# A change to a kernel

A Trainium2 kernel in raw Bass. Each change is traced through the code before it is run; then its result is given, and at the end why.

## The inputs

From the reference program:

~~~python
kernel_name = 'mk_seq_postln_d1_jaxref_r8_22b81a'
_drawn_inputs = setup_inputs
def setup_inputs(seed: int=0):
    np.random.seed(seed)
    _w = jnp.asarray
    def _L0_attn_setup():
        import jax, jax.numpy as jnp
        import numpy as np
        DIM = 512
        N_HEADS = 32
        N_KV_HEADS = 8
        HEAD_DIM = DIM // N_HEADS
        N_REP = N_HEADS // N_KV_HEADS
        ROPE_BASE = 500000.0
        B, S = (2, 256)
        def _rope_cos_sin(seq_len, head_dim):
            inv_freq = 1.0 / ROPE_BASE ** (jnp.arange(0, head_dim, 2, dtype=jnp.float32) / head_dim)
            t = jnp.arange(seq_len, dtype=jnp.float32)
            freqs = jnp.outer(t, inv_freq)
            return (jnp.cos(freqs), jnp.sin(freqs))
        def _apply_rope(x, cos, sin):
            half = x.shape[-1] // 2
            x1, x2 = (x[..., :half], x[..., half:])
            return jnp.concatenate([x1 * cos - x2 * sin, x2 * cos + x1 * sin], axis=-1)
        key = jax.random.key(seed)
        k1, k2, k3 = jax.random.split(key, 3)
        x = jax.random.normal(k1, (B, S, DIM), dtype=jnp.float32)
        qkv_out = (N_HEADS + 2 * N_KV_HEADS) * HEAD_DIM
        w_qkv = jax.random.normal(k2, (qkv_out, DIM), dtype=jnp.float32) * DIM ** (-0.5)
        w_o = jax.random.normal(k3, (DIM, DIM), dtype=jnp.float32) * DIM ** (-0.5)
        return {'x': x, 'w_qkv': w_qkv, 'w_o': w_o}
    _L0_attn_in = _L0_attn_setup()
    def _L0_ffn_setup():
        import jax, jax.numpy as jnp
        import numpy as np
        B, S, D, O, E, R = (4, 256, 512, 512, 8, 16)
        SCALING = 32.0 / 16.0
        MAX_THRESHOLD = 0.125
        key = jax.random.key(seed)
        ks = jax.random.split(key, 8)
        return {'x': jax.random.normal(ks[0], (B, S, D), jnp.float32), 'W_base': jax.random.normal(ks[1], (O, D), jnp.float32) * (1.0 / np.sqrt(D)), 'b_base': jax.random.normal(ks[2], (O,), jnp.float32) * 0.02, 'W_gate': jax.random.normal(ks[3], (E, D), jnp.float32) * (1.0 / np.sqrt(D)), 'W_thr': jax.random.normal(ks[4], (D,), jnp.float32) * (1.0 / np.sqrt(D)), 'b_thr': jax.random.normal(ks[5], (1,), jnp.float32) * 0.02, 'A_w': jax.random.normal(ks[6], (E, R, D), jnp.float32) * (1.0 / np.sqrt(D)), 'B_w': jax.random.normal(ks[7], (E, O, R), jnp.float32) * (1.0 / np.sqrt(R))}
    _L0_ffn_in = _L0_ffn_setup()
    _d = {'L0_attn_x': _L0_attn_in['x'], 'L0_attn_w_qkv': _L0_attn_in['w_qkv'], 'L0_attn_w_o': _L0_attn_in['w_o'], 'L0_ffn_W_base': _L0_ffn_in['W_base'], 'L0_ffn_b_base': _L0_ffn_in['b_base'], 'L0_ffn_W_gate': _L0_ffn_in['W_gate'], 'L0_ffn_W_thr': _L0_ffn_in['W_thr'], 'L0_ffn_b_thr': _L0_ffn_in['b_thr'], 'L0_ffn_A_w': _L0_ffn_in['A_w'], 'L0_ffn_B_w': _L0_ffn_in['B_w']}
    _x0 = _d['L0_attn_x']
    _d['L0_attn_x'] = jax.random.normal(jax.random.fold_in(jax.random.key(seed), 1), (4, 256, 512), dtype=_x0.dtype)
    del _x0
    return _d
def setup_inputs(seed=0):
    import zlib
    import numpy as np
    out = dict(_drawn_inputs(seed))
    spreads = {}
    factors = {'L0_ffn_b_base': 5.53}
    for name, (base, spread) in spreads.items():
        noise = np.random.default_rng([zlib.crc32(name.encode()), seed]).standard_normal(out[name].shape)
        drawn = base * np.exp(spread * noise) if base else spread * noise
        out[name] = jnp.asarray(drawn.astype(out[name].dtype))
    for name, factor in factors.items():
        out[name] = (out[name] * factor).astype(out[name].dtype)
    return out
~~~

## The kernel

This version passes the check below. Parts that the changes do not touch are left out, as marked.

~~~python
from contextlib import ExitStack
import math
import concourse.bass as bass
from concourse import mybir
F32 = mybir.dt.float32
F32R = mybir.dt.float32r
BF16 = mybir.dt.bfloat16
F16 = mybir.dt.float16
ALU = mybir.AluOpType
ACT = mybir.ActivationFunctionType
AX = mybir.AxisListType
P = 128
B, S, D = 4, 256, 512
NT = S // P
KC = D // P
G, R, DH = 8, 4, 16
H = G * R
QK = (R + 1) * P
QKV = QK + G * DH
E, LR = 8, 16
AG = E * LR + E + 2
EPS = 1e-5
SCALING = 2.0
MAX_THRESHOLD = 0.125
SCALE = 1.0 / math.sqrt(DH)
LIFT = math.log(1024.0) / SCALE
Q_PARTS = (0, 1, 0, 1, 2, 0)
K_PARTS = (0, 0, 1, 1, 0, 2)
ROWS = 16 * len(Q_PARTS)
VC = 3 * DH + 1
UNITS = B * G
# ... lines 32 to 39 stand in the diff
        def sb(name, shape, dt):
            return ctx.enter_context(nc.sbuf_tensor(name, shape, dt))
        def sem(name):
            return ctx.enter_context(nc.semaphore(name))
        raw = sb("raw", [P, 3, QKV], F32)
        wq_hi, wq_lo = (sb(n, [P, KC, QKV], F32R) for n in ("wq_hi", "wq_lo"))
        wo_hi, wo_lo = (sb(n, [P, KC, D], F32R) for n in ("wo_hi", "wo_lo"))
        wb_hi, wb_lo = (sb(n, [P, KC, D], F32R) for n in ("wb_hi", "wb_lo"))
        ag_hi, ag_lo = (sb(n, [P, KC, AG], F32R) for n in ("ag_hi", "ag_lo"))
        bw_hi, bw_lo = (sb(n, [P, D], F32R) for n in ("bw_hi", "bw_lo"))
        xT_raw = sb("xT_raw", [P, KC, S], F32)
        xT_hi, xT_lo = (sb(n, [P, KC, S], F32R) for n in ("xT_hi", "xT_lo"))
# ... lines 52 to 57 left out
        k_aug = [sb(f"k_aug{i}", [ROWS + 2, G, S], BF16) for i in range(2)]
        v_aug = sb("v_aug", [P, V_RING, NT, G, VC], BF16)
        v_rest = sb("v_rest", [P, NT, G, DH], F32)
        neg_max = sb("neg_max", [P, 2, NT, 4 * R], F32)
        m_part = [sb(f"m_part{i}", [NT * 4 * R, P], BF16) for i in range(2)]
        prob = sb("prob", [P, 2, PCOLS], F32)
# ... lines 64 to 67 left out
        attn = sb("attn", [P, NT, D], F32)
        aT_hi, aT_lo = (sb(n, [P, NT, KC, P], F32R) for n in ("aT_hi", "aT_lo"))
        s_buf = sb("s_buf", [P, NT, D], F32)
        y_buf = sb("y_buf", [P, NT, D], F32)
        stats = sb("stats", [P, NT, 6], F32)
# ... lines 73 to 78 stand in the diff
        gate_c = sb("gate_c", [P, 2, NT], F32)
        gate_r = sb("gate_r", [P, 2, NT], F32)
        gate_t = sb("gate_t", [P, NT], F32)
        gate_w = sb("gate_w", [P, NT, E], F32)
        w_sum = sb("w_sum", [P, NT], F32)
        w_inv = sb("w_inv", [P, NT], F32)
        h_w = sb("h_w", [P, NT, E * LR], F32)
        hT_hi, hT_lo = (sb(n, [P, NT, P], F32R) for n in ("hT_hi", "hT_lo"))
        ident = sb("ident", [P, P], F32)
        ident_b = sb("ident_b", [P, P], BF16)
        mask_b = sb("mask_b", [P, P], BF16)
        b_row = sb("b_row", [P, D], F32)
        b_thr = sb("b_thr", [P, 1], F32)
        tables = sb("tables", [P, 2, S], F32)
        half = sb("half", [P, NT], F32)
        score = [ctx.enter_context(nc.psum_tensor(f"score{i}", [P, 512], F32)) for i in range(2)]
        st_a = ctx.enter_context(nc.psum_tensor("st_a", [P, 1024], F32))
# ... lines 96 to 102 stand in the diff
        raw_lo = sem("raw_lo")
        xT_in, x_in, small_in = sem("xT_in"), sem("x_in"), sem("small_in")
        xT_hi_done, xT_lo_done = sem("xT_hi_done"), sem("xT_lo_done")
        consts, ones = sem("consts"), sem("ones")
        acc_full, acc_free = sem("acc_full"), sem("acc_free")
        turn_full, turn_free = sem("turn_full"), sem("turn_free")
# ... lines 109 to 113 left out
        score_full, score_free = sem("score_full"), sem("score_free")
        st_full, exp_done, masked, p1_done = sem("st_full"), sem("exp_done"), sem("masked"), sem("p1_done")
        p2_dve, p2_pool = sem("p2_dve"), sem("p2_pool")
        pv_done, o_evac, o_scaled = sem("pv_done"), sem("o_evac"), sem("o_scaled")
        turn_hi = sem("turn_hi")
        stat_done, rstd_done, ln_done, yb_done = sem("stat_done"), sem("rstd_done"), sem("ln_done"), sem("yb_done")
# ... lines 120 to 152 stand in the diff
        chunks += [(ag, KC * AG, ag_hi[:, :, :].rearrange("p k n -> p (k n)"),
                    ag_lo[:, :, :].rearrange("p k n -> p (k n)"), 1.0)]
        chunks += [(bw, D, bw_hi[:, :], bw_lo[:, :], SCALING)]
        chunk_step = {n: 1 + (n - KC) for n in range(KC, len(chunks))}
        block = ctx.enter_context(nc.Block())
        @block.sync
        def _(sp):
# ... lines 160 to 180 left out
            def fill_max(b, half_):
                n = 2 * b + half_
                sp.wait_ge(turn_free, nth(("max", b, half_), TURN) + 1)
                for c in range(2):
                    for t in range(NT):
                        sp.dma_start(q_aug[b % 2][ROWS + c:ROWS + c + 1, 4 * R * half_:4 * R * (half_ + 1), t * P:(t + 1) * P],
                                     m_part[c][t * 4 * R:(t + 1) * 4 * R, :]).then_inc(max_in[n % 2], 16)
            load_xT(0)
            for n in range(3):
                load_chunk(n)
            sp.dma_start(tables[:, :, :], tab).then_inc(small_in, 16)
            sp.dma_start(b_row[:, :], bbase).then_inc(small_in, 16)
# ... lines 193 to 204 stand in the diff
                            sp.wait_ge(acc_free, nth(("wo", b - 1, 1), ACC) + 1)
                        sp.dma_start(x_tok[:, :, :], x[b]).then_inc(x_in, 16)
                for kind, b, t in tasks(j):
                    if kind == "split":
# ... lines 209 to 217 left out
        def _(pe):
            def take(task, kinds, full, free):
                n = nth(task, kinds)
                if n:
                    pe.wait_ge(free, n)
            def three(dst, a_hi, a_lo, b_hi, b_lo, first, last):
# ... lines 224 to 286 stand in the diff
                pe.wait_ge(p1_done, u + 1)
                pe.wait_ge(p2_dve, u + 1)
                pe.wait_ge(p2_pool, u + 1)
# ... lines 290 to 296 left out
                for t in range(NT):
                    for r in range(R):
                        dst = o_view[:, R * t + r, :]
                        at = [(r * S + t * P, 0)] + ([(R * S + r * P, 1)] if t else [])
                        for c, kb in at:
                            for pp in (p1, p2):
                                last = pe.matmul(dst, pp[:, i, c:c + P], v[kb], start=(kb == 0 and pp is p1),
                                                 stop=((c, kb) == at[-1] and pp is p2))
                last.then_inc(pv_done, 1)
# ... lines 306 to 362 stand in the diff
            def high(n):
                act.wait_ge(raw_in[n % 3], 16 * (n // 3 + 1))
                _, cols, hi, _, scale = chunks[n]
                act.activation(hi, raw[:, n % 3, 0:cols], ACT.Copy, scale=scale).then_inc(raw_hi, 1)
# ... lines 367 to 371 left out
            def qkv(b, i):
                act.wait_ge(acc_full, nth(("qkv", b, i), ACC) + 1)
                n = 3 * b + i
                if n:
                    act.wait_ge(rope_done, n)
                w = 2 * S if i < 2 else S
                act.activation(swapped[0:64, 0:w], acc[64:128, 0:w], ACT.Copy).then_inc(swap_done, 1)
                act.activation(swapped[64:128, 0:w], acc[0:64, 0:w], ACT.Copy).then_inc(swap_done, 1)
                if i == 2:
                    if b >= V_RING:
                        act.wait_ge(pv_done, G * (b - V_RING + 1))
                    v = v_aug[:, b % V_RING, :, :, :]
                    src = acc[:, S:2 * S].rearrange("p (t g d) -> p t g d", t=NT, g=G)
# ... lines 385 to 399 stand in the diff
                if u >= 2:
                    act.wait_ge(pv_done, u - 1)
                act.activation(p1[:, i, :], prob[:, i, :], ACT.Copy).then_inc(p1_done, 1)
            def turned(task):
                kind, b, t = task
                act.wait_ge(turn_full, nth(task, TURN) + 1)
                if kind == "attnT" and b:
# ... lines 407 to 425 stand in the diff
                    act.wait_ge(consts, 4)
                for t in range(NT):
                    act.activation(gate_e[:, t, :], h_raw[:, t, E * LR:E * LR + E], ACT.Exp, bias=neg_top[:, t:t + 1],
                                   accum_out=gate_c[:, 0, t:t + 1]).then_inc(gate_act, 1)
                act.activation(gate_c[:, 1, :], h_raw[:, :, AG - 2], ACT.Exp, scale=-1.0,
                               bias=b_thr[:, 0:1]).then_inc(gate_act, 1)
# ... lines 432 to 436 left out
            def split_second(b):
                act.wait_ge(rest_done, b + 1)
                act.activation(part[1][:, :, :], qk[:, :, :], ACT.Copy).then_inc(part_done, 1)
            x_high(0)
            for n in range(KC):
                high(n)
            for i in range(3):
# ... lines 444 to 459 stand in the diff
                    if kind == "qkv":
                        qkv(b, t)
# ... lines 462 to 471 stand in the diff
                        gate(b)
        @block.vector
        def _(dve):
            links = [0]
            def link(ins):
                links[0] += 1
                ins.then_inc(dve_chain, 1)
                dve.wait_ge(dve_chain, links[0])
# ... lines 480 to 488 left out
            def qkv(b, i):
# ... lines 490 to 502 left out
                if i == 2:
                    ins = dve.tensor_tensor(v_rest[:, :, :, :],
                                            acc[:, S:2 * S].rearrange("p (t g d) -> p t g d", t=NT, g=G),
                                            v_aug[:, b % V_RING, :, :, 0:DH], ALU.subtract)
                    ins.then_inc(v_step, 1)
# ... lines 508 to 531 stand in the diff
            def second_part(u):
                i = u % 2
                dve.wait_ge(p1_done, u + 1)
                c = slice(0, R * S)
                dve.tensor_tensor(p2[:, i, c], prob[:, i, c], p1[:, i, c], ALU.subtract).then_inc(p2_dve, 1)
            def gather(u):
                i = u % 2
                dve.wait_ge(pv_done, u + 1)
                if u >= 2:
                    dve.wait_ge(o_scaled, u - 1)
                dve.tensor_reduce(o_sum[:, i, :, :], o_view[:, :, 0:3 * DH].rearrange("p n (c d) -> p n d c", c=3),
                                  AX.X, ALU.add).then_inc(o_evac, 1)
                dve.reciprocal(o_inv[:, i, :], o_view[:, :, 3 * DH]).then_inc(o_evac, 1)
            def turned(task):
# ... lines 546 to 555 stand in the diff
                dve.wait_ge(acc_full, nth(task, ACC) + 1)
                if kind == "wo":
                    dve.wait_ge(x_in, 16 * (b + 1))
# ... lines 559 to 561 left out
                else:
                    dve.wait_ge(yb_done, NT * b + t + 1)
                    res, dst = s_buf[:, t, :], y_buf[:, t, :]
                dve.tensor_tensor(dst, acc[:, :], res, ALU.add).then_inc(acc_free, 1)
# ... lines 566 to 591 stand in the diff
                if b:
                    dve.wait_ge(turn_full, nth(("hT", b - 1, NT - 1), TURN) + 1)
                for t in range(NT):
                    ins = dve.tensor_tensor(h_w[:, t, :].rearrange("p (e r) -> p e r", e=E),
# ... lines 596 to 601 stand in the diff
            x_low(0)
            for n in range(KC):
# ... lines 604 to 638 stand in the diff
            def link(ins):
                links[0] += 1
                ins.then_inc(pool_chain, 1)
                pool.wait_ge(pool_chain, links[0])
# ... lines 643 to 653 left out
            def qkv(b, i):
                n = 3 * b + i
                tiles = 2 if i < 2 else 1
                w = tiles * S
                pool.wait_ge(swap_done, 2 * n + 2)
                sin = tables[:, 1:2, :].broadcast_to([P, tiles, S])
                swap = swapped[:, 0:w].rearrange("p (i t) -> p i t", i=tiles)
                link(pool.tensor_tensor(swap, swap, sin, ALU.mult))
                pool.wait_ge(acc_free, nth(("qkv", b, i), ACC) + 1)
                if b and i == 0:
                    pool.wait_ge(part_done, 3 * b)
                pool.tensor_tensor(qk[:, 2 * i:2 * i + tiles, :].rearrange("p i t -> p (i t)"), roped_cos[:, 0:w],
                                   swapped[:, 0:w], ALU.add).then_inc(rope_done, 1)
                if i == 2:
                    pool.wait_ge(v_step, 4 * b + 3)
                    pool.tensor_tensor(v_aug[:, b % V_RING, :, :, 2 * DH:3 * DH], v_rest[:, :, :, :],
                                       v_aug[:, b % V_RING, :, :, DH:2 * DH], ALU.subtract).then_inc(v_step, 1)
# ... lines 671 to 688 left out
            def scale(u):
                b, g = divmod(u, G)
                i = u % 2
                pool.wait_ge(o_evac, 2 * u + 2)
                if b and g == 0:
                    pool.wait_ge(turn_full, nth(("attnT", b - 1, NT - 1), TURN) + 1)
                dst = attn[:, :, g * R * DH:(g + 1) * R * DH].rearrange("p t (r d) -> p t r d", r=R)
                src = o_sum[:, i, :, :].rearrange("p (t r) d -> p t r d", t=NT)
                inv = o_inv[:, i, :].rearrange("p (t r) -> p t r", t=NT).unsqueeze(3).broadcast_to([P, NT, R, DH])
                pool.tensor_tensor(dst, src, inv, ALU.mult).then_inc(o_scaled, 1)
# ... lines 699 to 710 stand in the diff
                    mask(j - LAG_ST)
                for task in tasks(j):
                    kind, b, t = task
                    if kind == "qkv":
# ... lines 715 to 717 left out
                    if kind == "wo":
                        inverse_deviation(4 * b + t, t)
                    if kind == "ffn":
                        inverse_deviation(4 * b + 2 + t, t)
# ... lines 722 to 729 stand in the diff
    import concourse.bacc as bacc
    from concourse.bass_utils import run_bass_kernel_spmd
    x = np.asarray(L0_attn_x)
    half_, freq, group = np.meshgrid(np.arange(2), np.arange(DH // 2), np.arange(G), indexing="ij")
# ... lines 734 to 769 left out
~~~

## The check

Each version is built for the chip and then run in the instruction-level simulator with its race detector on. The run must end, and the outputs must be finite and agree with the reference within bounds. A version can fail by a data race, a semaphore race, a deadlock, NaN or inf, wrong values, a read of memory that it has not written, or a refusal by the build. The simulator fills memory that was never written with NaN and refuses most reads of bytes that still belong to an earlier tile.

## Change 1, to the kernel above

~~~diff
--- before.py
+++ after.py
@@ -32,8 +32,8 @@
 PCOLS = R * S + R * P
 MASKED = -1e37
 V_RING = 3
-LAG_ST, LAG_SPLIT, LAG_PV = 6, 7, 8
-STEPS = UNITS + 2 * G
+LAG_ST, LAG_SPLIT, LAG_PV, LAG_GATHER = 6, 7, 8, 9
+STEPS = UNITS + 2 * G + 1
 def build(nc, xT, x, wqkv, wo, wb, ag, bw, bbase, bthr, tab, out):
     ctx = ExitStack()
     with ctx:
@@ -73,6 +73,7 @@
         mean_var = sb("mean_var", [P, NT, 2], F32)
         var_eps = sb("var_eps", [P, NT], F32)
         rstd = sb("rstd", [P, NT], F32)
+        shift = sb("shift", [P, NT], F32)
         h_raw = sb("h_raw", [P, NT, AG], F32)
         neg_top = sb("neg_top", [P, NT], F32)
         gate_e = sb("gate_e", [P, NT, E], F32)
@@ -96,7 +97,7 @@
         st_b = ctx.enter_context(nc.psum_tensor("st_b", [P, 512], F32))
         o_ps = ctx.enter_context(nc.psum_tensor("o_ps", [P, 512], F32))
         acc = ctx.enter_context(nc.psum_tensor("acc", [P, 512], F32))
-        turn = ctx.enter_context(nc.psum_tensor("turn", [P, 512], F32))
+        turn_ps = ctx.enter_context(nc.psum_tensor("turn", [P, 512], F32))
         o_view = o_ps[:, 0:NT * R * VC].rearrange("p (n c) -> p n c", c=VC)
         raw_in = [sem(f"raw_in{i}") for i in range(3)]
         raw_hi = sem("raw_hi")
@@ -120,33 +121,39 @@
         gate_act, gate_dve, hw_done = sem("gate_act"), sem("gate_dve"), sem("hw_done")
         dve_chain, pool_chain = sem("dve_chain"), sem("pool_chain")
         stored = [sem(f"stored{i}") for i in range(NT)]
+        ACC, TURN = ("qkv", "wo", "adapt", "ffn"), ("max", "attnT", "yT", "hT")
         def tasks(j):
             todo = []
             if j % 4 == 0 and 0 < j <= UNITS:
                 todo.append(("max", (j - 1) // G, (j // 4 - 1) % 2))
             for b in range(B):
                 first = G * (b - 1)
-                if b and j in (first + 2, first + 3, first + 4):
-                    todo.append(("qkv", b, j - first - 2))
-                if b and j == first + 5:
-                    todo.append(("split", b, 0))
+                if b:
+                    todo += {
+                        first + (b == 1): [("qkv", b, 0)],
+                        first + 3: [("qkv", b, 1)],
+                        first + 5: [("qkv", b, 2)],
+                        first + 6: [("split", b, 0)],
+                    }.get(j, [])
                 t0 = G * b + 16
                 todo += {
                     t0: [("attnT", b, 0), ("attnT", b, 1)],
                     t0 + 1: [("wo", b, 0)],
                     t0 + 2: [("norm1", b, 0), ("wo", b, 1)],
                     t0 + 3: [("norm1", b, 1), ("yT", b, 0), ("yT", b, 1)],
-                    t0 + 4: [("adapt", b, 0), ("adapt", b, 1)],
-                    t0 + 5: [("gate", b, 0), ("hT", b, 0), ("hT", b, 1)],
-                    t0 + 6: [("ffn", b, 0)],
-                    t0 + 7: [("norm2", b, 0), ("ffn", b, 1), ("norm2", b, 1)],
+                    t0 + 4: [("adapt", b, 0)],
+                    t0 + 5: [("gate", b, 0)],
+                    t0 + 6: [("hT", b, 0), ("hT", b, 1), ("ffn", b, 0)],
+                    t0 + 7: [("norm2", b, 0), ("ffn", b, 1)],
+                    t0 + 8: [("norm2", b, 1)],
                 }.get(j, [])
             return todo
+        def turns(j):
+            return [t for t in tasks(j) if t[0] in TURN]
         prologue = [("qkv", 0, 0), ("qkv", 0, 1), ("qkv", 0, 2), ("split", 0, 0)]
-        order = prologue + [t for j in range(STEPS + 8) for t in tasks(j)]
+        order = prologue + [t for j in range(STEPS) for t in tasks(j)]
         def nth(task, kinds):
             return sum(t[0] in kinds for t in order[:order.index(task)])
-        ACC, TURN = ("qkv", "wo", "adapt", "ffn"), ("max", "attnT", "yT", "hT")
         chunks = [(wqkv[:, k, :], QKV, wq_hi[:, k, :], wq_lo[:, k, :], 1.0) for k in range(KC)]
         chunks += [(wo[:, k, :], D, wo_hi[:, k, :], wo_lo[:, k, :], 1.0) for k in range(KC)]
         chunks += [(wb[:, k, :], D, wb_hi[:, k, :], wb_lo[:, k, :], 1.0) for k in range(KC)]
@@ -193,12 +200,12 @@
             sp.dma_start(b_thr[:, :], bthr).then_inc(small_in, 16)
             load_chunk(3)
             fill_aug(0)
-            for j in range(STEPS + 8):
+            for j in range(STEPS):
                 for n in chunk_step:
                     if chunk_step[n] == j + 1:
                         load_chunk(n)
                 for b in range(B):
-                    if j == G * (b - 1) and b:
+                    if b and j == max(G * (b - 1) - 3, 0):
                         load_xT(b)
                     if j == G * b + 14:
                         if b:
@@ -224,63 +231,88 @@
                 pe.matmul(dst, a_hi, b_hi, start=first, stop=False)
                 pe.matmul(dst, a_hi, b_lo, start=False, stop=False)
                 return pe.matmul(dst, a_lo, b_hi, start=False, stop=last)
-            def qkv(b, i):
-                take(("qkv", b, i), ACC, acc_full, acc_free)
-                pe.wait_ge(xT_hi_done, b + 1)
-                pe.wait_ge(xT_lo_done, b + 1)
-                for tile in ((2 * i, 2 * i + 1) if i < 2 else (R,)):
-                    dst = acc[:, (tile % 2) * S:(tile % 2 + 1) * S] if i < 2 else acc[:, 0:S]
-                    for k in range(KC):
-                        if b == 0 and i == 0 and tile == 0:
-                            pe.wait_ge(raw_hi, k + 1)
-                            pe.wait_ge(raw_lo, k + 1)
-                        c = slice(tile * P, (tile + 1) * P)
-                        last = three(dst, wq_hi[:, k, c], wq_lo[:, k, c], xT_hi[:, k, :], xT_lo[:, k, :],
-                                     k == 0, k == KC - 1)
-                if i == 2:
-                    for t in range(NT):
+            def dense_quarter(task, q):
+                kind, b, t = task
+                if q == 0:
+                    take(task, ACC, acc_full, acc_free)
+                if kind == "qkv":
+                    if q == 0 and t == 0:
+                        pe.wait_ge(xT_hi_done, b + 1)
+                        pe.wait_ge(xT_lo_done, b + 1)
+                    if t < 2:
+                        tile, ks, dst = 2 * t + q // 2, (2 * (q % 2), 2 * (q % 2) + 1), acc[:, (q // 2) * S:(q // 2 + 1) * S]
+                    elif q < 2:
+                        tile, ks, dst = R, (2 * q, 2 * q + 1), acc[:, 0:S]
+                    if t < 2 or q < 2:
+                        for k in ks:
+                            if b == 0 and t == 0 and q < 2:
+                                pe.wait_ge(raw_hi, k + 1)
+                                pe.wait_ge(raw_lo, k + 1)
+                            c = slice(tile * P, (tile + 1) * P)
+                            last = three(dst, wq_hi[:, k, c], wq_lo[:, k, c], xT_hi[:, k, :], xT_lo[:, k, :],
+                                         k == 0, k == KC - 1)
+                    else:
                         for k in range(KC):
-                            c = slice(t * P, (t + 1) * P)
-                            last = three(acc[:, S + t * P:S + (t + 1) * P], xT_hi[:, k, c], xT_lo[:, k, c],
+                            c = slice((q - 2) * P, (q - 1) * P)
+                            last = three(acc[:, S + (q - 2) * P:S + (q - 1) * P], xT_hi[:, k, c], xT_lo[:, k, c],
                                          wq_hi[:, k, QK:QKV], wq_lo[:, k, QK:QKV], k == 0, k == KC - 1)
-                last.then_inc(acc_full, 1)
-            def scores(u):
+                elif kind == "adapt":
+                    tt = q // 2
+                    pe.wait_ge(turn_free, nth(("yT", b, tt), TURN) + 1)
+                    for k in (2 * (q % 2), 2 * (q % 2) + 1):
+                        if b == 0 and q == 0:
+                            pe.wait_ge(raw_lo, 3 * KC + 1)
+                        last = three(acc[:, tt * S:tt * S + AG], aT_hi[:, tt, k, :], aT_lo[:, tt, k, :],
+                                     ag_hi[:, k, :], ag_lo[:, k, :], k == 0, k == KC - 1)
+                else:
+                    if q == 0:
+                        pe.wait_ge(turn_free, nth(("attnT" if kind == "wo" else "yT", b, t), TURN) + 1)
+                        if b == 0 and t == 0:
+                            pe.wait_ge(raw_lo, 2 * KC if kind == "wo" else 3 * KC + 2)
+                    hi, lo = (wo_hi, wo_lo) if kind == "wo" else (wb_hi, wb_lo)
+                    last = three(acc[:, :], aT_hi[:, t, q, :], aT_lo[:, t, q, :], hi[:, q, :], lo[:, q, :],
+                                 q == 0, q == KC - 1 and kind == "wo")
+                    if kind == "ffn" and q == KC - 1:
+                        pe.wait_ge(turn_free, nth(("hT", b, t), TURN) + 1)
+                        last = three(acc[:, :], hT_hi[:, t, :], hT_lo[:, t, :], bw_hi[:, :], bw_lo[:, :], False, True)
+                if q == 3:
+                    last.then_inc(acc_full, 1)
+            def scores(u, n):
                 b, g = divmod(u, G)
-                if g == 0:
+                if g == 0 and n == 0:
                     pe.wait_ge(aug_in[b % 2], 16 * 12 * (b // 2 + 1))
                     if b == 0:
                         pe.wait_ge(consts, 3)
                 q, k = q_aug[b % 2], k_aug[b % 2]
-                for n, (t, heads) in enumerate(((0, (0, 1, 2, 3)), (1, (0, 1)), (1, (2, 3)))):
-                    use = 3 * u + n
-                    if use >= 2:
-                        pe.wait_ge(score_free, use - 1)
-                    width = (t + 1) * P
-                    for i, r in enumerate(heads):
-                        pe.matmul(score[use % 2][:, i * width:(i + 1) * width],
-                                  q[0:ROWS, R * g + r, t * P:(t + 1) * P], k[0:ROWS, g, 0:width],
-                                  start=True, stop=False)
-                        last = pe.matmul(score[use % 2][:, (i + 1) * width - P:(i + 1) * width],
-                                         ident_b[:, :], mask_b[:, :], start=False, stop=True)
-                    last.then_inc(score_full, 1)
-            def scores_t(u):
+                t, heads = ((0, (0, 1, 2, 3)), (1, (0, 1)), (1, (2, 3)))[n]
+                use = 3 * u + n
+                if use >= 2:
+                    pe.wait_ge(score_free, use - 1)
+                width = (t + 1) * P
+                for i, r in enumerate(heads):
+                    pe.matmul(score[use % 2][:, i * width:(i + 1) * width],
+                              q[0:ROWS, R * g + r, t * P:(t + 1) * P], k[0:ROWS, g, 0:width],
+                              start=True, stop=False)
+                    last = pe.matmul(score[use % 2][:, (i + 1) * width - P:(i + 1) * width],
+                                     ident_b[:, :], mask_b[:, :], start=False, stop=True)
+                last.then_inc(score_full, 1)
+            def scores_t(u, late):
                 b, g = divmod(u, G)
-                if g % 4 == 0:
+                if g % 4 == 0 and not late:
                     n = 2 * b + g // 4
                     pe.wait_ge(max_in[n % 2], 64 * (n // 2 + 1))
                 if u == 0:
                     pe.wait_ge(ones, 2)
                 if u:
-                    pe.wait_ge(exp_done, 2 * u - 1)
+                    pe.wait_ge(exp_done, 2 * u if late else 2 * u - 1)
                 q, k = q_aug[b % 2], k_aug[b % 2]
-                for i in range(2):
-                    last = pe.matmul(st_a[:, i * 512:(i + 1) * 512], k[:, g, 0:P],
-                                     q[:, R * g + 2 * i:R * g + 2 * i + 2, :], start=True, stop=True)
+                if late:
+                    last = pe.matmul(st_b[:, :], k[:, g, P:S], q[:, R * g:R * g + R, P:S], start=True, stop=True)
+                else:
+                    for i in range(2):
+                        last = pe.matmul(st_a[:, i * 512:(i + 1) * 512], k[:, g, 0:P],
+                                         q[:, R * g + 2 * i:R * g + 2 * i + 2, :], start=True, stop=True)
                 last.then_inc(st_full, 1)
-                if u:
-                    pe.wait_ge(exp_done, 2 * u)
-                pe.matmul(st_b[:, :], k[:, g, P:S], q[:, R * g:R * g + R, P:S],
-                          start=True, stop=True).then_inc(st_full, 1)
             def values(u):
                 b, g = divmod(u, G)
                 i = u % 2
@@ -306,57 +338,56 @@
             def max_turn(b, half_):
                 take(("max", b, half_), TURN, turn_full, turn_free)
                 pe.wait_ge(score_free, 3 * 4 * (2 * b + half_ + 1))
-                pe.transpose(turn[0:NT * 4 * R, 0:P], neg_max[:, half_, :, :].rearrange("p t h -> p (t h)"),
+                pe.transpose(turn_ps[0:NT * 4 * R, 0:P], neg_max[:, half_, :, :].rearrange("p t h -> p (t h)"),
                              ident[:, :]).then_inc(turn_full, 1)
             def turn_rows(task, src, ready, count):
                 take(task, TURN, turn_full, turn_free)
                 pe.wait_ge(ready, count)
                 for k in range(KC):
-                    last = pe.transpose(turn[:, k * P:(k + 1) * P], src[:, k * P:(k + 1) * P], ident[:, :])
+                    last = pe.transpose(turn_ps[:, k * P:(k + 1) * P], src[:, k * P:(k + 1) * P], ident[:, :])
                 last.then_inc(turn_full, 1)
-            def dense(task, hi, lo, extra=False):
-                _, b, t = task
-                take(task, ACC, acc_full, acc_free)
-                pe.wait_ge(turn_free, nth(("attnT" if task[0] == "wo" else "yT", b, t), TURN) + 1)
-                if b == 0 and t == 0:
-                    pe.wait_ge(raw_lo, {"wo": 8, "adapt": 13, "ffn": 14}[task[0]])
-                    pe.wait_ge(raw_hi, {"wo": 8, "adapt": 13, "ffn": 14}[task[0]])
-                n = hi.shape[2]
-                for k in range(KC):
-                    last = three(acc[:, 0:n], aT_hi[:, t, k, :], aT_lo[:, t, k, :], hi[:, k, :], lo[:, k, :],
-                                 k == 0, k == KC - 1 and not extra)
-                if extra:
-                    pe.wait_ge(turn_free, nth(("hT", b, t), TURN) + 1)
-                    last = three(acc[:, :], hT_hi[:, t, :], hT_lo[:, t, :], bw_hi[:, :], bw_lo[:, :], False, True)
-                last.then_inc(acc_full, 1)
+            def turn(j, n):
+                if n >= len(turns(j)):
+                    return
+                task = turns(j)[n]
+                kind, b, t = task
+                if kind == "max":
+                    max_turn(b, t)
+                if kind == "attnT":
+                    turn_rows(task, attn[:, t, :], o_scaled, G * (b + 1))
+                if kind == "yT":
+                    turn_rows(task, y_buf[:, t, :], ln_done, 4 * b + t + 1)
+                if kind == "hT":
+                    take(task, TURN, turn_full, turn_free)
+                    pe.wait_ge(hw_done, b + 1)
+                    pe.transpose(turn_ps[:, 0:P], h_w[:, t, :], ident[:, :]).then_inc(turn_full, 1)
+            def dense(j, q):
+                for task in tasks(j):
+                    if task[0] in ACC:
+                        dense_quarter(task, q)
             for i in range(3):
-                qkv(0, i)
-            for j in range(STEPS + 8):
-                if j < UNITS:
-                    scores(j)
-                if 0 <= j - LAG_ST < UNITS:
-                    scores_t(j - LAG_ST)
-                for task in tasks(j):
-                    kind, b, t = task
-                    if kind == "qkv":
-                        qkv(b, t)
-                    if kind == "max":
-                        max_turn(b, t)
-                    if kind == "attnT":
-                        turn_rows(task, attn[:, t, :], o_scaled, G * (b + 1))
-                    if kind == "yT":
-                        turn_rows(task, y_buf[:, t, :], ln_done, 4 * b + t + 1)
-                    if kind == "hT":
-                        take(task, TURN, turn_full, turn_free)
-                        pe.wait_ge(hw_done, b + 1)
-                        pe.transpose(turn[:, 0:P], h_w[:, t, :], ident[:, :]).then_inc(turn_full, 1)
-                    if kind == "wo":
-                        dense(task, wo_hi, wo_lo)
-                    if kind == "adapt":
-                        dense(task, ag_hi, ag_lo)
-                    if kind == "ffn":
-                        dense(task, wb_hi, wb_lo, extra=True)
-                if 0 <= j - LAG_PV < UNITS:
+                for q in range(4):
+                    dense_quarter(("qkv", 0, i), q)
+            for j in range(STEPS):
+                first, second, third = j < UNITS, 0 <= j - LAG_ST < UNITS, 0 <= j - LAG_PV < UNITS
+                if first:
+                    scores(j, 0)
+                dense(j, 0)
+                turn(j, 0)
+                if first:
+                    scores(j, 1)
+                dense(j, 1)
+                if second:
+                    scores_t(j - LAG_ST, False)
+                turn(j, 1)
+                dense(j, 2)
+                if first:
+                    scores(j, 2)
+                turn(j, 2)
+                dense(j, 3)
+                if second:
+                    scores_t(j - LAG_ST, True)
+                if third:
                     values(j - LAG_PV)
         @block.scalar
         def _(act):
@@ -385,15 +416,17 @@
                     act.activation(v[:, :, :, 0:DH], src, ACT.Copy).then_inc(v_step, 1)
                     act.wait_ge(v_step, 4 * b + 2)
                     act.activation(v[:, :, :, DH:2 * DH], v_rest[:, :, :, :], ACT.Copy).then_inc(v_step, 1)
-            def exps(u):
+            def exps(u, late):
                 i = u % 2
-                if u >= 2:
-                    act.wait_ge(p2_dve, u - 1)
-                    act.wait_ge(p2_pool, u - 1)
-                act.wait_ge(st_full, 2 * u + 1)
-                act.activation(prob[:, i, 0:R * S], st_a[:, :], ACT.Exp, scale=SCALE).then_inc(exp_done, 1)
-                act.wait_ge(st_full, 2 * u + 2)
-                act.activation(prob[:, i, R * S:PCOLS], st_b[:, :], ACT.Exp, scale=SCALE).then_inc(exp_done, 1)
+                if not late:
+                    if u >= 2:
+                        act.wait_ge(p2_dve, u - 1)
+                        act.wait_ge(p2_pool, u - 1)
+                    act.wait_ge(st_full, 2 * u + 1)
+                    act.activation(prob[:, i, 0:R * S], st_a[:, :], ACT.Exp, scale=SCALE).then_inc(exp_done, 1)
+                else:
+                    act.wait_ge(st_full, 2 * u + 2)
+                    act.activation(prob[:, i, R * S:PCOLS], st_b[:, :], ACT.Exp, scale=SCALE).then_inc(exp_done, 1)
             def first_part(u):
                 i = u % 2
                 act.wait_ge(masked, 2 * u + 2)
@@ -407,19 +440,31 @@
                     act.wait_ge(acc_full, nth(("ffn", b - 1, t), ACC) + 1)
                 if kind == "yT":
                     act.wait_ge(acc_full, nth(("wo", b, t), ACC) + 1)
-                act.activation(aT_hi[:, t, :, :].rearrange("p k q -> p (k q)"), turn[:, :], ACT.Copy).then_inc(turn_hi, 1)
+                act.activation(aT_hi[:, t, :, :].rearrange("p k q -> p (k q)"), turn_ps[:, :], ACT.Copy).then_inc(turn_hi, 1)
             def h_turned(task):
                 kind, b, t = task
                 act.wait_ge(turn_full, nth(task, TURN) + 1)
                 if b:
                     act.wait_ge(acc_full, nth(("ffn", b - 1, t), ACC) + 1)
-                act.activation(hT_hi[:, t, :], turn[:, 0:P], ACT.Copy).then_inc(turn_hi, 1)
+                act.activation(hT_hi[:, t, :], turn_ps[:, 0:P], ACT.Copy).then_inc(turn_hi, 1)
             def adapt(task):
                 kind, b, t = task
                 act.wait_ge(acc_full, nth(task, ACC) + 1)
                 if b:
                     act.wait_ge(hw_done, b)
-                act.activation(h_raw[:, t, :], acc[:, 0:AG], ACT.Copy).then_inc(acc_free, 1)
+                act.activation(h_raw[:, :, :], acc[:, :].rearrange("p (t n) -> p t n", t=NT)[:, :, 0:AG],
+                               ACT.Copy).then_inc(acc_free, 1)
+            def normalize(n, src, dst, t):
+                act.wait_ge(rstd_done, n + 1)
+                act.activation(dst, src, ACT.Identity, bias=shift[:, t:t + 1],
+                               scale=rstd[:, t:t + 1]).then_inc(ln_done, 1)
+            def turn(j, n):
+                if n < len(turns(j)):
+                    task = turns(j)[n]
+                    if task[0] in ("attnT", "yT"):
+                        turned(task)
+                    if task[0] == "hT":
+                        h_turned(task)
             def gate(b):
                 act.wait_ge(gate_dve, b + 1)
                 if b == 0:
@@ -444,16 +489,26 @@
                 qkv(0, i)
             split_first(0)
             split_second(0)
-            for j in range(STEPS + 8):
+            for j in range(STEPS):
+                for kind, b, t in tasks(j):
+                    if kind == "norm1":
+                        normalize(4 * b + t, s_buf[:, t, :], y_buf[:, t, :], t)
+                    if kind == "norm2":
+                        normalize(4 * b + 2 + t, y_buf[:, t, :], s_buf[:, t, :], t)
                 if 0 <= j - LAG_SPLIT < UNITS:
                     first_part(j - LAG_SPLIT)
+                turn(j, 0)
                 if 0 <= j - LAG_ST < UNITS:
-                    exps(j - LAG_ST)
+                    exps(j - LAG_ST, False)
+                turn(j, 1)
+                turn(j, 2)
+                if 0 <= j - LAG_ST < UNITS:
+                    exps(j - LAG_ST, True)
                 for n in chunk_step:
                     if chunk_step[n] == j:
                         high(n)
                 for b in range(1, B):
-                    if j == G * (b - 1) + 1:
+                    if j == G * (b - 1) - 1 or (b == 1 and j == 0):
                         x_high(b)
                 for task in tasks(j):
                     kind, b, t = task
@@ -462,10 +517,6 @@
                     if kind == "split":
                         split_first(b)
                         split_second(b)
-                    if kind in ("attnT", "yT"):
-                        turned(task)
-                    if kind == "hT":
-                        h_turned(task)
                     if kind == "adapt":
                         adapt(task)
                     if kind == "gate":
@@ -508,24 +559,24 @@
                     dve.wait_ge(v_step, 4 * b + 2)
                     ins = dve.engine_nop()
                 ins.then_inc(acc_free, 1)
-            def maxima(u):
+            def maximum(u, i):
                 b, g = divmod(u, G)
                 n = u // 4
-                if u % 4 == 0 and n >= 2:
+                if u % 4 == 0 and i == 0 and n >= 2:
                     dve.wait_ge(turn_full, nth(("max", (n - 2) // 2, n % 2), TURN) + 1)
-                for i, (t, first, heads) in enumerate(((0, 0, 4), (1, 0, 2), (1, 2, 2))):
-                    use = 3 * u + i
-                    dve.wait_ge(score_full, use + 1)
-                    at = R * (g % 4) + first
-                    dve.tensor_reduce(neg_max[:, n % 2, t, at:at + heads],
-                                      score[use % 2][:, :].rearrange("p (h k) -> p h k", h=heads), AX.X, ALU.max,
-                                      negate=True).then_inc(score_free, 1)
+                t, first, heads = ((0, 0, 4), (1, 0, 2), (1, 2, 2))[i]
+                use = 3 * u + i
+                dve.wait_ge(score_full, use + 1)
+                at = R * (g % 4) + first
+                dve.tensor_reduce(neg_max[:, n % 2, t, at:at + heads],
+                                  score[use % 2][:, :].rearrange("p (h k) -> p h k", h=heads), AX.X, ALU.max,
+                                  negate=True).then_inc(score_free, 1)
             def max_parts(b, half_):
                 n = 2 * b + half_
                 dve.wait_ge(turn_full, nth(("max", b, half_), TURN) + 1)
                 if n:
                     dve.wait_ge(max_in[(n - 1) % 2], 64 * ((n - 1) // 2 + 1))
-                src = turn[0:NT * 4 * R, 0:P]
+                src = turn_ps[0:NT * 4 * R, 0:P]
                 link(dve.tensor_scalar(m_part[0][:, :], src, LIFT, None, ALU.add))
                 dve.scalar_tensor_tensor(m_part[1][:, :], src, LIFT, m_part[0][:, :], ALU.add,
                                          ALU.subtract).then_inc(turn_free, 1)
@@ -546,10 +597,10 @@
                 kind, b, t = task
                 dve.wait_ge(turn_hi, nth(task, ("attnT", "yT", "hT")) + 1)
                 if kind == "hT":
-                    hi, lo, src = hT_hi[:, t, :], hT_lo[:, t, :], turn[:, 0:P]
+                    hi, lo, src = hT_hi[:, t, :], hT_lo[:, t, :], turn_ps[:, 0:P]
                 else:
                     hi, lo = (x_[:, t, :, :].rearrange("p k q -> p (k q)") for x_ in (aT_hi, aT_lo))
-                    src = turn[:, :]
+                    src = turn_ps[:, :]
                 dve.tensor_tensor(lo, src, hi.bitcast(F32), ALU.subtract).then_inc(turn_free, 1)
             def statistics(task):
                 kind, b, t = task
@@ -566,26 +617,36 @@
                 dve.wait_ge(acc_free, nth(task, ACC) + 1)
                 link(dve.bn_stats(stats[:, t, :], dst))
                 dve.bn_aggr(mean_var[:, t, :], stats[:, t, :]).then_inc(stat_done, 1)
-            def normalize(n, src, dst, t):
-                dve.wait_ge(rstd_done, n + 1)
-                dve.tensor_scalar(dst, src, mean_var[:, t, 0:1], rstd[:, t:t + 1], ALU.subtract,
-                                  ALU.mult).then_inc(ln_done, 1)
-            def gate(b):
-                dve.wait_ge(acc_free, nth(("adapt", b, NT - 1), ACC) + 1)
+            def chained(ins):
+                links[0] += 1
+                ins.then_inc(dve_chain, 1)
+            def after_chained():
+                dve.wait_ge(dve_chain, links[0])
+            wide = [P, NT, E]
+            def gate_top(b):
+                dve.wait_ge(acc_free, nth(("adapt", b, 0), ACC) + 1)
                 dve.tensor_reduce(neg_top[:, :], h_raw[:, :, E * LR:E * LR + E], AX.X, ALU.max,
                                   negate=True).then_inc(gate_dve, 1)
+            def gate_one(b):
                 dve.wait_ge(gate_act, 3 * (b + 1))
-                link(dve.tensor_scalar(gate_c[:, 1, :], gate_c[:, 1, :], 1.0, None, ALU.add))
+                chained(dve.tensor_scalar(gate_c[:, 1, :], gate_c[:, 1, :], 1.0, None, ALU.add))
+            def gate_inverse(b):
+                after_chained()
                 link(dve.reciprocal(gate_r[:, :, :], gate_c[:, :, :]))
-                wide = [P, NT, E]
-                link(dve.tensor_scalar(gate_t[:, :], gate_r[:, 1, :], MAX_THRESHOLD, None, ALU.mult))
-                link(dve.tensor_tensor(gate_w[:, :, :], gate_e[:, :, :],
-                                       gate_r[:, 0, :].unsqueeze(2).broadcast_to(wide), ALU.mult))
+                dve.tensor_scalar(gate_t[:, :], gate_r[:, 1, :], MAX_THRESHOLD, None, ALU.mult)
+                chained(dve.tensor_tensor(gate_w[:, :, :], gate_e[:, :, :],
+                                          gate_r[:, 0, :].unsqueeze(2).broadcast_to(wide), ALU.mult))
+            def gate_threshold(b):
+                after_chained()
                 link(dve.tensor_tensor(gate_w[:, :, :], gate_w[:, :, :],
                                        gate_t[:, :].unsqueeze(2).broadcast_to(wide), ALU.subtract))
-                link(dve.tensor_scalar(gate_w[:, :, :], gate_w[:, :, :], 0.0, None, ALU.max))
+                chained(dve.tensor_scalar(gate_w[:, :, :], gate_w[:, :, :], 0.0, None, ALU.max))
+            def gate_sum(b):
+                after_chained()
                 link(dve.tensor_reduce(w_sum[:, :], gate_w[:, :, :], AX.X, ALU.add))
-                link(dve.scalar_tensor_tensor(w_sum[:, :], w_sum[:, :], 0.0, w_sum[:, :], ALU.is_equal, ALU.add))
+                chained(dve.scalar_tensor_tensor(w_sum[:, :], w_sum[:, :], 0.0, w_sum[:, :], ALU.is_equal, ALU.add))
+            def gate_weights(b):
+                after_chained()
                 link(dve.reciprocal(w_inv[:, :], w_sum[:, :]))
                 link(dve.tensor_tensor(gate_w[:, :, :], gate_w[:, :, :],
                                        w_inv[:, :].unsqueeze(2).broadcast_to(wide), ALU.mult))
@@ -596,6 +657,13 @@
                                             h_raw[:, t, 0:E * LR].rearrange("p (e r) -> p e r", e=E),
                                             gate_w[:, t, :].unsqueeze(2).broadcast_to([P, E, LR]), ALU.mult)
                 ins.then_inc(hw_done, 1)
+            def turn(j, n):
+                if n < len(turns(j)):
+                    task = turns(j)[n]
+                    if task[0] == "max":
+                        max_parts(task[1], task[2])
+                    else:
+                        turned(task)
             for i in range(2):
                 dve.memset(k_aug[i][ROWS:ROWS + 2, :, :], 1.0).then_inc(ones, 1)
             dve.memset(v_aug[:, :, :, :, 3 * DH:VC], 1.0).then_inc(ones, 1)
@@ -604,35 +672,46 @@
                 low(n)
             for i in range(3):
                 qkv(0, i)
-            for j in range(STEPS + 8):
-                if j < UNITS:
-                    maxima(j)
+            for j in range(STEPS):
+                first = j < UNITS
+                gates = [b for kind, b, t in tasks(j) if kind == "gate"]
+                for b in gates:
+                    gate_top(b)
+                if first:
+                    maximum(j, 0)
+                if 0 <= j - LAG_GATHER < UNITS:
+                    gather(j - LAG_GATHER)
+                for b in gates:
+                    gate_one(b)
+                turn(j, 0)
                 if 0 <= j - LAG_SPLIT < UNITS:
                     second_part(j - LAG_SPLIT)
+                for b in gates:
+                    gate_inverse(b)
+                if first:
+                    maximum(j, 1)
+                for b in gates:
+                    gate_threshold(b)
+                turn(j, 1)
+                if first:
+                    maximum(j, 2)
+                for b in gates:
+                    gate_sum(b)
+                turn(j, 2)
                 for n in chunk_step:
                     if chunk_step[n] == j:
                         low(n)
                 for b in range(1, B):
-                    if j == G * (b - 1) + 1:
+                    if j == G * (b - 1) - 1 or (b == 1 and j == 0):
                         x_low(b)
                 for task in tasks(j):
                     kind, b, t = task
                     if kind == "qkv":
                         qkv(b, t)
-                    if kind == "max":
-                        max_parts(b, t)
-                    if kind in ("attnT", "yT", "hT"):
-                        turned(task)
                     if kind in ("wo", "ffn"):
                         statistics(task)
-                    if kind == "norm1":
-                        normalize(4 * b + t, s_buf[:, t, :], y_buf[:, t, :], t)
-                    if kind == "norm2":
-                        normalize(4 * b + 2 + t, y_buf[:, t, :], s_buf[:, t, :], t)
-                    if kind == "gate":
-                        gate(b)
-                if 0 <= j - LAG_PV < UNITS:
-                    gather(j - LAG_PV)
+                for b in gates:
+                    gate_weights(b)
         @block.gpsimd
         def _(pool):
             links = [0]
@@ -699,12 +778,15 @@
             def inverse_deviation(n, t):
                 pool.wait_ge(stat_done, n + 1)
                 link(pool.tensor_scalar(var_eps[:, t:t + 1], mean_var[:, t, 1:2], EPS, 0.0, ALU.add, ALU.add))
-                pool.tensor_tensor(rstd[:, t:t + 1], var_eps[:, t:t + 1], half[:, t:t + 1],
-                                   ALU.pow).then_inc(rstd_done, 1)
+                link(pool.tensor_tensor(rstd[:, t:t + 1], var_eps[:, t:t + 1], half[:, t:t + 1], ALU.pow))
+                pool.tensor_scalar(shift[:, t:t + 1], mean_var[:, t, 0:1], rstd[:, t:t + 1], -1.0, ALU.mult,
+                                   ALU.mult).then_inc(rstd_done, 1)
             for i in range(3):
                 qkv(0, i)
             split(0)
-            for j in range(STEPS + 8):
+            for j in range(STEPS):
+                if 0 <= j - LAG_GATHER < UNITS:
+                    scale(j - LAG_GATHER)
                 if 0 <= j - LAG_SPLIT < UNITS:
                     second_part(j - LAG_SPLIT)
                 if 0 <= j - LAG_ST < UNITS:
@@ -722,8 +804,6 @@
                     if kind == "norm1":
                         pool.wait_ge(ln_done, 4 * b + t + 1)
                         pool.tensor_tensor(s_buf[:, t, :], y_buf[:, t, :], b_row[:, :], ALU.add).then_inc(yb_done, 1)
-                if 0 <= j - LAG_PV < UNITS:
-                    scale(j - LAG_PV)
 def kernel(L0_attn_x, L0_attn_w_qkv, L0_attn_w_o, L0_ffn_W_base, L0_ffn_b_base, L0_ffn_W_gate, L0_ffn_W_thr,
            L0_ffn_b_thr, L0_ffn_A_w, L0_ffn_B_w):
     import numpy as np
~~~

### Trace

1. Hunks in order.
   - Constants: LAG_GATHER = 9, STEPS = 32+16+1 = 49, and loops run over STEPS instead of STEPS + 8 (56).
   - New SBUF `shift` [P, NT]; the PSUM handle `turn` is renamed `turn_ps`.
   - `tasks`: qkv/split moved, one adapt per b, gate, hT and norm2 moved; new `turns`; ACC and TURN defined earlier.
   - SP: `load_xT(b)` three steps earlier.
   - PE: dense work cut in quarters on `acc`; scores and scores_t split; turns placed between them; raw_hi waits dropped in wo/adapt/ffn.
   - ACT: exps split, adapt reads both halves of `acc`, normalize arrives from DVE, x_high moved.
   - DVE: maxima split, gate in six pieces with `chained`/`after_chained`, gather one step later.
   - Pool: `shift` computed after rstd; scale moved to the step's start at lag 9.

2. Names. `turns` reads TURN, now defined above it. Each engine's local `turn` function hides nothing, because every printed PSUM use says `turn_ps`. `("adapt", b, NT-1)` became `("adapt", b, 0)` in gate_top. No printed line asks for adapt(b,1), so `order.index` finds its tasks.

3. Can two dense tasks share a step and mix their quarters in `acc`? With t0 = 8b+16, the ACC steps mod 8 are wo 1 and 2, adapt 4, ffn 6 and 7, and qkv 0, 3, 5. The exception is qkv(1,0) at j=1, while the first wo is at 17. One task per step, so `for task in tasks(j)` in `dense` finds at most one.

4. Accumulation groups. For qkv t<2, q=0,1 accumulate k=0..3 into acc[:,0:256]; q=2 then starts columns 256:512. The first half is complete by then and its data stays. For t=2, q=0,1 fill tile R with k=0..3, q=2 and q=3 each do a whole 128-column group. Adapt: tt=0 fills 0:138 and tt=1 fills 256:394, in sequence. For wo, q is k. For ffn, the stop comes on the hT product at q=3. Work between quarters goes to the score, st_a and turn banks, so no open group is cleared.

5. Dropped raw_hi waits. The counts 8, 13, 14 survive on raw_lo. Does raw_lo imply raw_hi? The body of `low` is left out; a residual needs the high part, but that line is unseen. By time, the last chunk is step 1+(13-4)=10, and wo starts at 16. ACT's high(13) also precedes its later turned(attnT(0,0)) at step 16, whose turn_hi leads through DVE's turn_free to PE's wait. That orders every high before the first wo without the unseen line.

6. xT. load_xT(1) is at step 0, x_high(1) at the end of step 0, qkv(1,0) at step 1 behind `xT_hi_done, b + 1`. For b=2: load at 5, x_high at 7, previous qkv(1,2) at 5, next qkv(2,0) at 8. The WAR wait inside x_high is left out, but the program positions admit it.

7. Does scores deadlock against the split maxima? At unit j, scores(j,1) wants score_free ≥ 3j (unit j-1 done); scores(j,2) wants 3j+1, which is maximum(j,0). DVE issues maximum(j,0) before any gate or turn wait.

8. The gate at j=21 is the sharpest loop. DVE gate_one waits `gate_act, 3 * (b + 1)`; ACT gate(0) stands behind exps(15, late), which waits for st_full 32; PE posts that after scores(21,2), needing score_free 64, which maximum(21,0) supplies. PE's dense is qkv(3,2), whose acc_free comes from adapt(0,0) on ACT at step 20; there are no turns at 21. exps(15, early) needs p2 of unit 13, done at step 20. In ACT's task list, b=0's gate precedes b=3's qkv(3,2), so ACT does not first wait on DVE's v_rest. At 29, 37 and 45 no qkv coincides. The loop opens.

9. Three turns at j=16: max, attnT0, attnT1. PE turn 1 wants turn_free from DVE max_parts and o_scaled 8. Unit 7's values were issued at 15; gather(7) precedes DVE's turn 0, and scale(7) opens Pool's step. Of this step's work, ACT's exps early needs only scores_t early, issued before turn 1. attnT1 waits for DVE turn 1, behind maximum(16,1), whose scores precede it on PE. scores(16,2) precedes turn 2. Late scores_t follows turn 2, as exps late follows ACT's turn 2.

10. hT at 22: hw_done 1 comes from gate_weights at the end of step 21. ffn q=3 waits for hT(0,0), turned by ACT and DVE at turn 0. Pool handles ffn(0,0) before split(3), and ACT's split_second waits for it only after its turns and exps.

11. Lag 9: values(u) at step u+8, gather at u+9. At step j PE ends with values(j-8), presumably behind evacuation of j-9 (lines left out); gather(j-9) needs only values(j-9) from step j-1, so neither blocks the other. `o_scaled, u - 1` protects o_sum. attn's first overwrite, unit 8b at step 8b+9, waits for attnT(b-1,1) at step 8b+8. Unit 31 is scaled at 40, and the last norm2 is at 48 < 49.

12. exps halves: prob's reuse is guarded by p2_dve and p2_pool ≥ u-1 in the early half; the late half follows on ACT. st_a's rewrite waits exp_done 2u-1, st_b's 2u; increments come in that order.

13. normalize on ACT. `shift` is written by Pool with a link after rstd, and rstd_done is on the shift instruction, so ACT sees both. Identity(rstd·x − mean·rstd) is the same function; [P,1] scale and bias are legal for ACTIVATE. s_buf and y_buf reads follow DVE through stat_done and rstd_done. Could Pool overwrite shift[t] too soon? For ffn(b,t), Pool itself waited `ln_done, 4 * b + t + 1`. For wo(b+1,t), ACT's attnT at step t0+8 follows norm2, and leads through PE, acc_full and stat_done to Pool.

14. y_buf: ACT's norm1(b+1) follows norm2(b) by the same chain, from ACT's attnT through PE, acc_full and stat_done to Pool's rstd_done. The ffn write on DVE waits for yb_done, and acc_full comes after PE's yT. ln_done order norm1 0, 1, norm2 0, 1 matches 4b+1..4b+4. Against the store's read of s_buf, the wait is in left-out lines unaltered by the diff.

15. Adapt: one ACT read of [P,2,138] at stride 256, out h_raw [P,2,138], one acc_free; `nth` counts it once.

16. gate_t carries no increment. Its reader in gate_threshold waits for the chain count of the later gate_w multiply, which reads nothing of gate_t. ScalarE/VectorE queues are strict FIFO by the Trainium skill's PSUM page, and one instruction's full run lies between writer and reader. The Trainium skill's VectorE page removes a stale read by one intervening op, and here there is also a semaphore wait. gate_c, gate_r, gate_w and w_sum each have a wait before use; interposed `link` calls only raise links[0].

17. Weighing: no step left a cycle, lost guard or wrong region. The riskiest new access is ACT's read of `shift` and rstd, closed by `rstd_done, n + 1`; next is the gate's mid-step wait, opened by maximum(j,0) being issued first. Residual doubt lies in left-out waits (x_high, stored) and in gate_t. The forecast is a pass.

Verdict before the run: it passes the check (chance of passing: 83 in 100).

### Result

The version passed the check.

## Why change 1 passed

A near version deadlocked:

~~~text
DeadlockException: Deadlock detected!
simulate(): machine quiescent with 44 timeline(s) still parked — deadlock:
  core 0 I-2811: parked on SemWait { wait: SyncWait { sync_type: semaphore, id: 112, ant_name: Some("acc_full"), wait_mode: sem_ge_imm, wait_value: Some(4), wait_reg: None }, receive_overhead_ns: 4 }
  core 0 I-325: parked on SemWait { wait: SyncWait { sync_type: semaphore, id: 109, ant_name: Some("xT_lo_done"), wait_mode: sem_ge_imm, wait_value: Some(2), wait_reg: None }, receive_overhead_ns: 29 }
[cut]
~~~

From that version to this one:

~~~diff
--- before.py
+++ after.py
@@ -131,5 +131,5 @@
                 if b:
                     todo += {
-                        first: [("qkv", b, 0)],
+                        first + (b == 1): [("qkv", b, 0)],
                         first + 3: [("qkv", b, 1)],
                         first + 5: [("qkv", b, 2)],
@@ -665,4 +665,7 @@
                     else:
                         turned(task)
+            for i in range(2):
+                dve.memset(k_aug[i][ROWS:ROWS + 2, :, :], 1.0).then_inc(ones, 1)
+            dve.memset(v_aug[:, :, :, :, 3 * DH:VC], 1.0).then_inc(ones, 1)
             x_low(0)
             for n in range(KC):
~~~

The place most easily broken is the first quarter of `("qkv", 1, 0)`. `dense(j, 0)` now stands on PE between `scores(j, 0)` and `scores(j, 1)`, and it waits for `xT_lo_done, b + 1`. DVE issues `x_low(b)` only at the end of a step, after `maximum(j, 2)`. So qkv must come at least one step after its `x_low`.

For b = 2 and 3, `j == G * (b - 1) - 1` gives steps 7 and 15, with qkv at 8 and 16. For b = 1 that formula gives -1, so `(b == 1 and j == 0)` puts `x_low(1)` in step 0, and `first + (b == 1): [("qkv", b, 0)]` moves qkv to step 1.

The near version had `first`, which is 0 for b = 1. PE then waited in step 0 for `xT_lo_done` 2. DVE, before reaching `x_low(1)`, needed the score that `scores(0, 1)` produces, which PE would issue only after that wait. I-325 parked on `xT_lo_done` 2 fits PE here. I-2811 parked on `acc_full` 4 is likely a consumer of qkv(1,0), the fourth ACC task. The part of the message shown does not name DVE's wait.

The diff also puts back the DVE memsets that post `ones`. No other printed line posts it, so without them PE's `pe.wait_ge(ones, 2)` in `scores_t(0, False)`, at step 6, would have hung too. That is a second fault and not the reported one, since PE was still in step 0.

The rule comes from the code: a producer placed at the end of one engine's step cannot serve a wait in the middle of another engine's same step when that engine's later work feeds a wait that stands ahead of the producer on the first.

On a chip. No chip run of this version is shown, and a pass in the simulator leaves that open.

The trace in hindsight. The forecast was right. Step 6 decided it, placing the b = 1 preparation at the end of step 0 and qkv(1,0) at step 1. It followed `x_high` only; the low half on DVE, which hung in the near version, was not traced, and step 17 ranked `shift` and the gate as riskiest instead.

Step 1 is false in "`load_xT(b)` three steps earlier" as a general claim: for b = 1, `max(G * (b - 1) - 3, 0)` is 0, the same step as before; only b = 2 and 3 move by three. The same step lists gate as moved, but it stays at `t0 + 5`, and of norm2 only t = 1 moves.

Step 5 is false in "wo starts at 16": `t0 + 1` is 17 for b = 0, as step 3 says, and 16 is the step of attnT; the ordering it draws still holds. Step 7 is false in "before any gate or turn wait": `gate_top(b)`, with its wait on `acc_free`, stands before `maximum(j, 0)`, and `maximum(j, 0)` itself waits for `turn_full` at every fourth unit from unit 8 on. Neither closes a loop, because adapt is one step earlier and the awaited max turn is of an earlier step.

Steps 6, 11 and 14 leaned on left-out waits, and step 5 avoided one by program order. The pass settles in the simulator the doubts about those waits and about `gate_t`.

To carry over. When work with a semaphore wait is moved between pieces of a step on one engine, check, for the first trip and its special case too, that the awaited increment does not stand behind the later pieces on another engine.
